# A change to a kernel

A Trainium2 kernel in Tile. Each change is traced through the code before it is run; then its result is given, and at the end why.

## The inputs

From the reference program:

~~~python
kernel_name = 'mk_gnn_resnorm_d1_gnn_r8_db2771'
_drawn_inputs = setup_inputs
def setup_inputs(seed: int=0):
    np.random.seed(seed)
    _w = jnp.asarray
    def _rec_inputs():
        import jax
        import jax.numpy as jnp
        _gk = jax.random.key(seed)
        x = -0.000202 + 1 * jax.random.normal(jax.random.fold_in(_gk, 1), (6250, 128), jnp.float32)
        _s = jax.random.randint(jax.random.fold_in(_gk, 2), (100000,), 0, 6250, jnp.int32)
        _d = jax.random.randint(jax.random.fold_in(_gk, 3), (100000,), 0, 6250, jnp.int32)
        _loop = jnp.arange(6250, dtype=jnp.int32)
        src = jnp.concatenate([_s, _d, _loop])
        dst = jnp.concatenate([_d, _s, _loop])
        _o = jnp.argsort(dst, stable=True)
        src = src[_o]
        dst = dst[_o]
        edge_attr_128 = -6.47781e-05 + 0.999943 * jax.random.normal(jax.random.fold_in(_gk, 11), (206250, 128), jnp.float32)
        return (x, src, dst, edge_attr_128)
    x, src, dst, edge_attr_128 = _rec_inputs()
    def _L0_gnn_setup():
        import jax, jax.numpy as jnp
        import numpy as np
        N_NODES = 6250
        N_EDGES = 200000
        DIM_H = 128
        N_HEADS = 8
        OUT_DIM = DIM_H // N_HEADS
        key = jax.random.key(seed)
        ks = jax.random.split(key, 7)
        scale = 1.0 / np.sqrt(DIM_H)
        return {'h': jax.random.normal(ks[0], (N_NODES, DIM_H), dtype=jnp.float32), 'edge_attr': jax.random.normal(ks[1], (N_EDGES, DIM_H), dtype=jnp.float32), 'WQ': jax.random.normal(ks[2], (DIM_H, DIM_H), dtype=jnp.float32) * scale, 'WK': jax.random.normal(ks[3], (DIM_H, DIM_H), dtype=jnp.float32) * scale, 'WV': jax.random.normal(ks[4], (DIM_H, DIM_H), dtype=jnp.float32) * scale, 'WE': jax.random.normal(ks[5], (DIM_H, DIM_H), dtype=jnp.float32) * scale, 'edge_index': jax.random.randint(ks[6], (2, N_EDGES), 0, N_NODES, dtype=jnp.int64)}
    _L0_gnn_all = _L0_gnn_setup()
    _L0_gnn_in = {k: v for k, v in _L0_gnn_all.items() if k in ('WQ', 'WK', 'WV', 'WE')}
    del _L0_gnn_all
    return {'x': x, 'src': src, 'dst': dst, 'edge_attr_128': edge_attr_128, 'L0_gnn_WQ': _L0_gnn_in['WQ'], 'L0_gnn_WK': _L0_gnn_in['WK'], 'L0_gnn_WV': _L0_gnn_in['WV'], 'L0_gnn_WE': _L0_gnn_in['WE']}
def setup_inputs(seed=0):
    import zlib
    import numpy as np
    out = dict(_drawn_inputs(seed))
    spreads = {}
    factors = {}
    for name, (base, spread) in spreads.items():
        noise = np.random.default_rng([zlib.crc32(name.encode()), seed]).standard_normal(out[name].shape)
        drawn = base * np.exp(spread * noise) if base else spread * noise
        out[name] = jnp.asarray(drawn.astype(out[name].dtype))
    for name, factor in factors.items():
        out[name] = (out[name] * factor).astype(out[name].dtype)
    return out
~~~

## The kernel

This version passes the check below.

~~~python
from contextlib import ExitStack
import concourse.bass as bass
import concourse.tile as tile
from concourse import mybir
from concourse.bass import ds
from concourse._compat import with_exitstack
F32 = mybir.dt.float32
I32 = mybir.dt.int32
BF16 = mybir.dt.bfloat16
U8 = mybir.dt.uint8
AF = mybir.ActivationFunctionType
ALU = mybir.AluOpType
AX = mybir.AxisListType
P = 128
N, E, D, H, DH = 6250, 206250, 128, 8, 16
NT = (E + P - 1) // P
EPAD = NT * P
B = 4
G = 4
HW = 64
HALF = 16
DRIFT = 24
LEFT, RIGHT = 1, 1
XC = LEFT + N + RIGHT
MW = D + H
CH = 8
GB = 13
XB = 12
LOCK = XB + 6
STEP = 3
GLEAD = 2
OHB = 3
TAIL = 8
NX = 7
LAST = NT - TAIL
QL = N // P
HEAD = 132
NG = (NT + G - 1) // G
AHEAD = 2
EB = 6
SLAG = 2
WT = 8
RC = 16
NJ = (NT + WT - 1) // WT
QW = 42
QP = 3
QROWS = QP * QW
QLOOK = 3
QREG = 16
COL0 = 26
COLP = (2,1)
COLN = 16
COLV = 64
COLL = 8
RING = 4096
MR = 3 * WT + 2
QR = 5
SUMS = 8
XT_AT = RING + P
NB = (N + P - 1) // P
def cut_batches():
    out, t = [], 0
    while t < NT:
        k = B
        if t >= NT - TAIL:
            k = 2 if NT - t > 3 else 1
        out.append(range(t, t + k))
        t += k
    return out
def column_tiles():
    batches = cut_batches()
    at = (COL0 + k * COLP[0] // COLP[1] for k in range(len(batches)))
    return [batches[b][-1] for b in at if b < len(batches) and batches[b][-1] < NT - TAIL - 4 * B]
def col_runs(v):
    n = len(column_tiles()) * (P - COLV, COLV)[v]
    return -(-n // (COLN * P))
def column_runs(srcT, v):
    import numpy as np
    cols = srcT.reshape(NT, P)[column_tiles()]
    cols = (cols[:, :P - COLV], cols[:, P - COLV:])[v].ravel()
    runs = np.zeros((col_runs(v) * P, COLN), cols.dtype)
    runs.ravel()[:len(cols)] = cols
    return np.ascontiguousarray(runs.reshape(col_runs(v), P, COLN).transpose(1, 0, 2).reshape(P, -1))
def pair_of(t):
    return (t // (2 * G), t // G % 2) if t < LAST else (NT, 1)
def pair_start(k):
    return (2 * k * G * N + NT // 2) // NT - DRIFT
def window_start(t):
    k, half = pair_of(t)
    return QL * P + HW if k == NT else pair_start(k) + HALF * half
def q_built(j):
    return min(NB, (j * N // NJ + 3 * P - 1) // P)
@with_exitstack
def edge_attention(ctx: ExitStack, tc: tile.TileContext, x, xT, srcT, srcA, srcV, dstT, dstB, dst0, bnd, loB, onB, onQ, eaT,
                   wq, wkv, we, out, kv, qtab, qs, relD, relO):
    nc = tc.nc
    cp = ctx.enter_context(tc.tile_pool(name="const", bufs=1))
    xz = cp.tile([P, XC, 2], F32, name="xz")
    xT_sb = xz[:, :, 0]
    C0 = min(NT, HEAD)
    src_sb = [cp.tile([P, C0], I32, name="src0"), cp.tile([P, max(1, NT - C0)], I32, name="src1")]
    nc.sync.dma_start(src_sb[0], srcT[:, :C0])
    wkv_sb = cp.tile([D, 2 * D], F32, name="wkv_sb")
    nc.scalar.dma_start(wkv_sb, wkv)
    wq_sb = cp.tile([D, D], F32, name="wq_sb")
    we_sb = cp.tile([D, D], F32, name="we_sb")
    nc.scalar.dma_start(we_sb, we)
    nc.scalar.dma_start(wq_sb, wq)
    steps5 = cp.tile([MR, WT * HW], BF16, name="steps5")
    steps_q = cp.tile([QR, QROWS], BF16, name="steps_q")
    nc.sync.dma_start(steps_q, onQ)
    nc.sync.dma_start(steps5, onB)
    ones = cp.tile([P, 1], F32, name="ones")
    nc.vector.memset(ones, 1.0)
    iota_f = cp.tile([P, P], F32, name="iota_f")
    shift = cp.tile([P, 3 * P], F32, name="shift")
    ident = cp.tile([P, P], F32, name="ident")
    onehots = [cp.tile([P, 2, B, P], F32, name=f"onehot{i}") for i in range(OHB)]
    cnt_i = cp.tile([1, 1], I32, name="cnt_i")
    batches = cut_batches()
    nbat = len(batches)
    col_batches = [t // B for t in column_tiles()]
    col_at = [cp.tile([P, col_runs(v), COLN], I32, name=f"col_at{v}") for v in range(2)]
    def src_col(t):
        return src_sb[0][:, t:t + 1] if t < C0 else src_sb[1][:, t - C0:t - C0 + 1]
    with ExitStack() as fast:
        ip = fast.enter_context(tc.tile_pool(name="init", bufs=1))
        ep = fast.enter_context(tc.tile_pool(name="edges", bufs=EB))
        cuts = [XC * i // NX for i in range(NX + 1)]
        for i, (a, b) in enumerate(zip(cuts, cuts[1:])):
            st = ep.tile([P, CH * P], F32, name="ea")
            nc.sync.dma_start(st[:, :b - a], xT[:, a:b])
            if i % 2:
                nc.vector.tensor_copy(xT_sb[:, a:b], st[:, :b - a])
            else:
                nc.scalar.copy(xT_sb[:, a:b], st[:, :b - a])
        lo_sb = ip.tile([P, 2, 2], I32, name="lo_sb")
        nc.scalar.dma_start(lo_sb, loB.rearrange("(g p) h -> p g h", p=P))
        io_i = ip.tile([P, 3 * P], I32, name="io_i")
        nc.gpsimd.iota(io_i, pattern=[[1, 3 * P]], base=-P, channel_multiplier=-1)
        io2 = ip.tile([P, P], I32, name="io2")
        nc.gpsimd.iota(io2, pattern=[[1, P]], base=0, channel_multiplier=0)
        nc.vector.tensor_scalar(shift[:HW], io_i[:HW], 0, None, op0=ALU.is_equal)
        nc.vector.tensor_scalar(shift[HW:], io_i[HW:], HALF - HW, None, op0=ALU.is_equal)
        nc.vector.tensor_scalar(ident, io_i[:, P:2 * P], 0, None, op0=ALU.is_equal)
        for h in range(2):
            for tl in onehots:
                nc.vector.memset(tl[:, h, :, HW - HW * h:P - HW * h], 0.0)
        nc.vector.tensor_copy(iota_f, io2)
        dB_sb = [ip.tile([P, WT * P], I32, name="dB_sb", bufs=1)]
        nc.scalar.dma_start(dB_sb[0][:min(P, NJ)], dstB[:min(P, NJ)])
        bnd_c = ip.tile([P, (NJ + P - 1) // P], I32, name="bnd_c")
        nc.scalar.dma_start(bnd_c, bnd[1:].rearrange("o (g p) -> p (o g)", p=P))
        starts = ip.tile([1, NJ], I32, name="starts")
        nc.scalar.dma_start(starts, dst0)
        bnd_r = ip.tile([1, NJ], I32, name="bnd_r")
        nc.scalar.dma_start(bnd_r, bnd[:1, :NJ])
        nc.vector.tensor_tensor(starts, starts, bnd_r, op=ALU.min)
        nc.vector.tensor_scalar(starts, starts, QP, None, op0=ALU.mult)
        third = ip.tile([P, 1], I32, name="third")
        nc.gpsimd.iota(third, pattern=[[0, 1]], base=0, channel_multiplier=21846)
        nc.vector.tensor_scalar(third, third, 16, None, op0=ALU.arith_shift_right)
        node = ip.tile([P, 1], F32, name="node")
        nc.vector.tensor_copy(node, third)
        cn = ip.tile([P, 16], F32, name="cn")
        nc.vector.memset(cn, 0.0)
        counts = []
        def count(rows, cl, vals, hi):
            nc.vector.tensor_scalar(cl, vals, 0.0, float(hi), op0=ALU.max, op1=ALU.min)
            nc.vector.tensor_tensor(cl, cl, vals, op=ALU.is_equal)
            nc.vector.tensor_reduce(cn[:rows, len(counts):len(counts) + 1], cl, axis=AX.X, op=ALU.add)
            counts.append(rows)
        counted = []
        def from_window(i):
            a, k = i * P, min(P, NJ - i * P)
            if i == len(dB_sb):
                dB_sb.append(ip.tile([P, WT * P], I32, name="dB_sb", bufs=1))
                nc.sync.dma_start(dB_sb[i][:k], dstB[a:a + k])
            d = dB_sb[i]
            w = ip.tile([P, 1], F32, name="wq0", bufs=2)
            nc.vector.tensor_tensor(w[:k], d[:k, :1], bnd_c[:k, i:i + 1], op=ALU.min)
            r = ip.tile([P, WT * P], BF16, name="relq", bufs=1)
            nc.vector.tensor_scalar(r[:k], d[:k], w[:k], None, op0=ALU.subtract)
            nc.sync.dma_start(relD[a:a + k, 0], r[:k])
            cl = ep.tile([P, CH * P], F32, name="ea")
            nc.vector.tensor_tensor(cl[:k], r[:k], r[:k], op=ALU.mult)
            r2 = ip.tile([P, WT * P], BF16, name="relq2", bufs=1)
            nc.scalar.copy(r2[:k], cl[:k])
            nc.sync.dma_start(relD[a:a + k, 1], r2[:k])
            v = ip.tile([P, WT * P], BF16, name="relv", bufs=1)
            nc.vector.tensor_tensor(v[:k], cl[:k], r2[:k], op=ALU.subtract)
            nc.sync.dma_start(relD[a:a + k, 2], v[:k])
            cl = ep.tile([P, CH * P], F32, name="ea")
            u = ip.tile([P, 2, WT * P], BF16, name="relo", bufs=1)
            nc.vector.tensor_tensor(u[:k, 0].rearrange("p (h e) -> p h e", h=2),
                                    d[:k].rearrange("p (h e) -> p h e", h=2),
                                    lo_sb[:k, i, :, None].to_broadcast([k, 2, WT * P // 2]), op=ALU.subtract)
            nc.sync.dma_start(relO[a:a + k, 0], u[:k, 0])
            nc.vector.tensor_tensor(cl[:k], u[:k, 0], u[:k, 0], op=ALU.mult)
            v = ip.tile([P, WT * P], BF16, name="relv", bufs=1)
            nc.scalar.copy(u[:k, 1], cl[:k])
            nc.sync.dma_start(relO[a:a + k, 1], u[:k, 1])
            nc.vector.tensor_tensor(v[:k], cl[:k], u[:k, 1], op=ALU.subtract)
            nc.sync.dma_start(relO[a:a + k, 2], v[:k])
            counted.append((k, u, r))
        def count_window():
            k, u, r = counted.pop(0)
            cl = ep.tile([P, CH * P], F32, name="ea")
            count(k, cl[:k], r[:k], QW - 1)
            count(k, cl[:k], u[:k, 0], HW - 1)
        def late_loads():
            if NT > C0:
                nc.sync.dma_start(src_sb[1], srcT[:, C0:])
        def count_inside():
            nc.vector.tensor_reduce(cn[:, :1], cn, axis=AX.X, op=ALU.add)
            pc = psT.tile([1, 1], F32, name="pc", tag="oT")
            nc.tensor.matmul(pc, cn[:, :1], ones, start=True, stop=True)
            nc.vector.tensor_copy(cnt_i, pc)
        gp = fast.enter_context(tc.tile_pool(name="gather", bufs=GB))
        wp = fast.enter_context(tc.tile_pool(name="work", bufs=3))
        sp = fast.enter_context(tc.tile_pool(name="sums", bufs=7))
        psE = fast.enter_context(tc.tile_pool(name="psE", bufs=1, space=bass.MemoryType.PSUM))
        psQ = fast.enter_context(tc.tile_pool(name="psQ", bufs=1, space=bass.MemoryType.PSUM))
        psT = fast.enter_context(tc.tile_pool(name="psT", bufs=2, space=bass.MemoryType.PSUM))
        psA = fast.enter_context(tc.tile_pool(name="psA", bufs=2, space=bass.MemoryType.PSUM))
        psX = fast.enter_context(tc.tile_pool(name="psX", bufs=1, space=bass.MemoryType.PSUM))
        psM = fast.enter_context(tc.tile_pool(name="psM", bufs=1, space=bass.MemoryType.PSUM))
        rows5 = [cp.tile([MR, P], BF16, name=f"rows5{i}") for i in range(3)]
        for tl in rows5:
            nc.vector.memset(tl, 1.0)
        exp_p = psX.tile([P, 2, B, H], F32, name="exp_p")
        def pair_bank(i, name, shape):
            pool, tag = ((psE, "eps"), (psT, "oT"), (psQ, "qps"), (psT, "oT"))[i % 4]
            return pool.tile(shape, F32, name=name, tag=tag)
        KB = 4
        def table(b0):
            st = ep.tile([P, CH * P], F32, name="ea").rearrange("p (k f) -> p k f", k=KB)
            blocks = range(b0, min(NB, b0 + KB))
            for b in blocks:
                n = min(P, N - b * P)
                ps = pair_bank(b, "kvacc", [P, 2 * D])
                made = nc.tensor.matmul(ps[:n], xT_sb[:, LEFT + b * P:LEFT + b * P + n], wkv_sb,
                                        start=True, stop=True)
                if b % 2:
                    nc.vector.tensor_copy(st[:n, b - b0, :], ps[:n])
                else:
                    nc.scalar.copy(st[:n, b - b0, :], ps[:n])
            full = [b for b in blocks if (b + 1) * P <= N]
            if full:
                nc.sync.dma_start(
                    kv[b0 * P:(b0 + len(full)) * P].rearrange("(b p) f -> p b f", p=P),
                    st[:, :len(full), :])
            if len(full) < len(blocks):
                b = blocks[-1]
                nc.sync.dma_start(kv[b * P:N], st[:N - b * P, b - b0, :])
            return made
        manual = []
        xbs, stores, norms, pending, ready, finished, loaded_x = {}, [], [], [], [], [], set()
        built, qwork, loaded, regs, rels = [], [], {}, [], {}
        def q_rows(q):
            n = min(P, N - q * P)
            ps = psT.tile([P, D], F32, name="qrows", tag="oT")
            nc.tensor.matmul(ps[:n], xT_sb[:, LEFT + q * P:LEFT + q * P + n], wq_sb, start=True, stop=True)
            yield ps
            st = wp.tile([P, QP, D], BF16, name="qst", bufs=2)
            r1 = wp.tile([P, D], F32, name="qr1", bufs=2)
            yield nc.vector.tensor_copy(st[:n, 0, :], ps[:n])
            yield nc.vector.tensor_tensor(r1[:n], ps[:n], st[:n, 0, :], op=ALU.subtract)
            yield nc.vector.tensor_copy(st[:n, 1, :], r1[:n])
            yield nc.vector.tensor_tensor(st[:n, 2, :], r1[:n], st[:n, 1, :], op=ALU.subtract)
            nc.sync.dma_start(qs[q * P * QP:(q * P + n) * QP].rearrange("(p s) f -> p s f", s=QP), st[:n])
            built.append(q)
        def build_q(until, now):
            while qwork or (now and len(built) < until):
                if not qwork:
                    qwork.append(q_rows(len(built)))
                if next(qwork[0], None) is None:
                    qwork.pop()
                if not now:
                    break
        def load_q(j):
            if j >= NJ or j in loaded:
                return
            if j % QREG == 0:
                regs[:] = nc.values_load_multi_w_load_instructions(
                    starts[0:1, j:min(NJ, j + QREG)], engines=(mybir.EngineType.SP,),
                    min_val=0, max_val=(N - QW) * QP,
                    skip_runtime_bounds_check_because="starts are bounded by bnd")[1]
            loaded[j] = wp.tile([QROWS, D], BF16, name="qw", bufs=QLOOK + 2)
            nc.sync.dma_start(loaded[j], qs[ds(regs[j % QREG], QROWS), :])
        rows_q = [cp.tile([QR, WT * P], BF16, name=f"rows_q{i}") for i in range(3)]
        for tl in rows_q:
            nc.vector.memset(tl, 1.0)
        def load_rel(c):
            if c < NJ and c not in rels:
                rels[c] = rows_q[c % 3]
                nc.sync.dma_start(rels[c][:3], relD[c])
        chunks, aggs, sums, st8, expanded = {}, {}, {}, {}, {}
        ohs, ohTs = {}, {}
        def load_chunk(c):
            if c in chunks or c * CH >= NT:
                return
            n = min(CH, NT - c * CH) * P
            tl = ep.tile([P, CH * P], F32, name="ea")
            nc.sync.dma_start(tl[:, :n], eaT[:, c * CH * P:c * CH * P + n])
            chunks[c] = tl
        def ea_tiles(t, n):
            load_chunk(t // CH)
            j = t % CH * P
            return chunks[t // CH][:, j:j + n * P]
        def lag(b):
            return max(STEP, 12 - (b - LOCK) // 16)
        col_tiles, xz_bytes = {}, xz.rearrange("p n z -> p (n z)").bitcast(U8)
        used = [0]
        copied, projected = [0, 0], []
        share = [P - COLV, COLV]
        ahead, read, at_hand = [[], []], [0, 0], [None, None]
        def addresses(v):
            while len(ahead[v]) < 2 and read[v] < len(col_batches) * share[v]:
                r = read[v] // COLN
                read[v] += COLN
                ahead[v].append(nc.values_load_multi_w_load_instructions(
                    col_at[v][r % P:r % P + 1, r // P],
                    engines=((mybir.EngineType.Activation, mybir.EngineType.DVE)[v],),
                    min_val=XT_AT + 8 * LEFT - 4, max_val=XT_AT + 8 * (LEFT + N - 1),
                    skip_runtime_bounds_check_because="edges name nodes")[1])
        def column(at, n, dt):
            at = at.with_bounds(min_val=XT_AT + 8 * LEFT - 4, max_val=XT_AT + 8 * (LEFT + N - 1),
                                guaranteed_mod_val=0, out_of_modulus=4)
            return xz_bytes[:, ds(at - XT_AT, n)].bitcast(dt)
        def due(b, v, part):
            n = int((b + part - 1 - COL0 + COLL) * COLP[1] * share[v] / COLP[0] + 1e-6) // (1 + v) * (1 + v)
            return min(n, len(col_batches) * share[v])
        def copy(v):
            c, (k, i) = copied[v] % COLN, divmod(copied[v], share[v])
            if c == 0:
                addresses(v)
                at_hand[v] = ahead[v].pop(0)
            copied[v] += 1 + v
            if k not in col_tiles:
                col_tiles[k] = wp.tile([P, P], F32, name="xcol", bufs=6)
            to, at = col_tiles[k], at_hand[v]
            if v:
                i += share[0]
                nc.vector.tensor_tensor(to.bitcast(I32)[:, i:i + 2], column(at[c], 8, I32),
                                        column(at[c + 1], 8, I32), op=ALU.bitwise_or)
            else:
                nc.scalar.copy(to[:, i:i + 1], column(at[c], 4, F32))
        def columns(b, part=1.0):
            while copied[0] < due(b, 0, part):
                copy(0)
        def run(b, part):
            if due(b, 1, part) - copied[1] >= COLN // 2:
                for i in range(COLN // 2):
                    if i == COLN // 4:
                        yield
                    if copied[1] < len(col_batches) * share[1]:
                        copy(1)
        def project_columns(b):
            if b not in col_batches:
                return
            g = gathered[b]
            k = col_batches.index(b)
            pk = psT.tile([P, 2 * D], F32, name="colkv", tag="oT")
            nc.tensor.matmul(pk, col_tiles.pop(k), wkv_sb, start=True, stop=True)
            projected.append((g, pk))
        def place_columns():
            while projected:
                g, pk = projected.pop()
                nc.scalar.copy(g[:, B - 1, :], pk)
        def gather(b, made=None):
            rows, f = (x, D) if b < XB else (kv, 2 * D)
            g = gp.tile([P, B, 2 * D], F32, name="kvrows")
            for i, t in enumerate(batches[b]):
                if b in col_batches and i == B - 1:
                    continue
                k = min(P, (E - t * P + 63) // 64 * 64)
                if k < P:
                    nc.vector.memset(g[k:, i, :], 0.0)
                ins = nc.gpsimd.indirect_dma_start(
                    out=g[:k, i, :f], out_offset=None, in_=rows,
                    in_offset=bass.IndirectOffsetOnAxis(ap=src_col(t)[:k], axis=0))
                if i == 0 and b >= LOCK:
                    made = expanded[b - lag(b)]
                if i == 0 and made is not None:
                    tc.add_manual_dep(ins.ins, made.ins.name,
                                      mybir.DependencyInfo(mybir.DependencyClass.Sync, mybir.DependencyReason.DATA),
                                      reason="gathers keep to TensorE's pace")
            return g
        def project(g, n):
            pt = psT.tile([P, B, P], F32, name="xtps", tag="oT")
            for i in range(n):
                nc.tensor.transpose(pt[:, i, :], g[:, i, :D], ident)
            xgT = wp.tile([P, B, P], F32, name="xgT", tag="kq", bufs=2)
            nc.scalar.copy(xgT[:, :n], pt[:, :n])
            for i in range(0, n, 2):
                k = min(2, n - i)
                pk = pair_bank(i // 2, "kvps", [P, 2, 2 * D])
                for j in range(k):
                    nc.tensor.matmul(pk[:, j, :], xgT[:, i + j, :], wkv_sb, start=True, stop=True)
                nc.scalar.copy(g[:, i:i + k, :], pk[:, :k, :])
        def pairs(b):
            return 2 if b % 2 == 0 and b + 1 < nbat and batches[b + 1][-1] < LAST else 1
        def load_rows(c):
            if c < NJ and c not in rows_in:
                rows_in.add(c)
                nc.sync.dma_start(rows5[c % 3][:3 * WT], relO[c].rearrange("r (t e) -> (r t) e", t=WT))
        marks, rows_in = {}, set()
        def stage_0(b):
            if b in ohs:
                return
            t0, n, k = batches[b][0], len(batches[b]), pairs(b)
            m = psT.tile([P, 2 * B, HW], F32, name="marks", tag="oT")
            n_ = n if k == 1 else 2 * B
            i0 = t0 % WT
            nc.tensor.matmul(m[:, :n_].rearrange("p t w -> p (t w)"), rows5[t0 // WT % 3],
                             steps5[:, i0 * HW:(i0 + n_) * HW], start=True, stop=True)
            oh = onehots[used[0] % OHB]
            used[0] += 1
            h = pair_of(t0)[1]
            for i in range(k):
                ohs[b + i] = oh[:, h + i]
            marks[b] = m, oh, h, n, k
        def mark(b):
            if b not in marks:
                return
            m, oh, h, n, k = marks.pop(b)
            base = oh[:, h, :n, HW * h:HW * h + HW]
            if k == 2:
                (p_, *dims) = [list(x) for x in base.ap]
                base = bass.AP(tensor=base.tensor, offset=base.offset, ap=[p_, [B * P + HW, 2], *dims])
                m = m.rearrange("p (k b) w -> p k b w", k=2)
            else:
                m = m[:, :n]
            nc.scalar.activation(base, m, AF.Relu)
        marks_t = {}
        def stage_0t(b):
            if b in marks_t or b in ohTs:
                return
            t0, n = batches[b][0], len(batches[b])
            m = psM.tile([QROWS, B * P], F32, name="marks_t")
            for i in range(0, n * P, WT * P - t0 % WT * P):
                e0 = (t0 * P + i) % (WT * P)
                w = min(n * P - i, WT * P - e0)
                nc.tensor.matmul(m[:, i:i + w], steps_q, rels[(t0 * P + i) // (WT * P)][:, e0:e0 + w], start=True, stop=True)
            marks_t[b] = m, n
        def mark_t(b):
            if b not in marks_t:
                return
            m, n = marks_t.pop(b)
            ohTs[b] = wp.tile([QROWS, B * P], BF16, name="onehotT", bufs=4)
            nc.scalar.activation(ohTs[b][:, :n * P], m[:, :n * P], AF.Relu)
        def stage_a(b, g):
            t0, n = batches[b][0], len(batches[b])
            if b < XB:
                project(g, n)
            ohT = ohTs.pop(b)
            pq = psQ.tile([P, B, D], F32, name="qps")
            for i in range(n):
                expanded[b] = nc.tensor.matmul(pq[:, i, :], ohT[:, i * P:i * P + P], loaded[t0 // WT],
                                               start=True, stop=True)
            pe = psE.tile([P, B, D], F32, name="eps")
            ea = ea_tiles(t0, n)
            for i in range(n):
                nc.tensor.matmul(pe[:, i, :], ea[:, i * P:i * P + P], we_sb, start=True, stop=True)
            st8[b] = [n, g, pq, pe]
        def products(b):
            n, g, pq, pe = st8[b]
            t0 = wp.tile([P, B, D], F32, name="kq", bufs=2)
            nc.vector.tensor_tensor(t0[:, :n], g[:, :n, :D], pq[:, :n], op=ALU.mult)
            yield
            nc.vector.tensor_tensor(t0[:, :n], t0[:, :n], pe[:, :n], op=ALU.mult)
            st8[b] = [n, g, t0]
        def group(b):
            a = b - b % 2
            return [a, a + 1] if pairs(a) == 2 else [b]
        scored, weighed = {}, {}
        def scores(b):
            n, g, t0 = st8[b]
            a = group(b)[0]
            if a == b:
                scored[a] = wp.tile([P, 2, B, H], F32, name="sc", bufs=2)
            nc.vector.tensor_reduce(scored[a][:, b - a, :n], t0[:, :n].rearrange("p b (h d) -> p b h d", h=H),
                                    axis=AX.X, op=ALU.add)
            st8[b] = [n, g]
            yield
            if group(b)[-1] == b:
                sc = scored[a] if a < b else scored[a][:, 0, :n]
                nc.vector.tensor_scalar(sc, sc, -20.0, 20.0, op0=ALU.max, op1=ALU.min)
        def weigh(b):
            a = group(b)[0]
            if group(b)[-1] != b:
                return
            n, sc = st8[b][0], scored.pop(a)
            m = wp.tile([P, 2, B, MW], F32, name="msg", bufs=2)
            if a < b:
                nc.scalar.activation(exp_p, sc, AF.Exp, scale=0.25)
                nc.scalar.activation(m[:, :, :, D:], sc, AF.Exp, scale=0.25)
            else:
                nc.scalar.activation(exp_p[:, b % 2, :n], sc[:, 0, :n], AF.Exp, scale=0.25)
                nc.scalar.activation(m[:, 0, :n, D:], sc[:, 0, :n], AF.Exp, scale=0.25)
            for u in group(b):
                weighed[u] = m[:, u - a]
        def windows(q):
            return [(k, pair_start(k) - q * P) for k in range(min(NT, LAST + 2 * G - 1) // (2 * G))
                    if -HW - HALF < pair_start(k) - q * P < P]
        def add_windows(ps, q, first, stop):
            parts = windows(q)
            for i, (k, s) in enumerate(parts):
                nc.tensor.matmul(ps, shift[:, P - s:2 * P - s], sums[k // 2][:, k % 2],
                                 start=first and i == 0, stop=stop and i == len(parts) - 1)
        fins = {}
        def finish(q):
            ps = psT.tile([P, MW], F32, name="finps", tag="oT")
            add_windows(ps, q, True, True)
            if q % 2 == 0:
                fins[q] = sp.tile([P, 2, MW], F32, name="fin", bufs=2)
            fin = fins[q - q % 2]
            nc.scalar.copy(fin[:, q % 2], ps)
            if q % 2:
                q -= 1
                pending.append(layernorm(nc, sp, fins.pop(q), xbs.pop(q), out, q, 2, stores))
        def messages(b):
            n, g = st8[b]
            nc.vector.tensor_tensor(
                weighed[b][:, :n, :D].rearrange("p b (h d) -> p b h d", h=H),
                g[:, :n, D:].rearrange("p b (h d) -> p b h d", h=H),
                exp_p[:, b % 2, :n, :, None].to_broadcast([P, n, H, DH]), op=ALU.mult)
        def stage_c(b):
            n, m, oh = st8.pop(b)[0], weighed.pop(b), ohs.pop(b)
            for i in range(n):
                t = batches[b][i]
                k, half = pair_of(t)
                q = t * N // NT // P
                if q % 2 == 0 and q < NB and q not in loaded_x:
                    loaded_x.add(q)
                    xbs[q] = load_x(nc, sp, x, q, min(2, NB - q))
                final = k == NT
                u = k if final else k // 2
                first = u not in aggs
                if first:
                    aggs[u] = psA.tile([P, 2, MW], F32, name="agg")
                    if final:
                        add_windows(aggs[u][:, 0], QL, True, False)
                tail = k == NT if t == NT - 1 else pair_of(t + 1)[0] != k
                nc.tensor.matmul(aggs[u][:, 0 if final else k % 2], oh[:, i, :], m[:, i, :],
                                 start=not final and t % (2 * G) == 0, stop=tail)
                if tail and final:
                    norms.extend(late + pending)
                    late.clear()
                    pending.clear()
                    while norms:
                        fill()
                    norms.append(layernorm(nc, sp, aggs.pop(u)[:, :1], xbs.pop(QL), out, QL, 1, stores))
                elif tail and (k % 2 == 1 or t == LAST - 1):
                    sums[u] = sp.tile([P, 2, MW], F32, name="sum", bufs=SUMS)
                    nc.scalar.copy(sums[u][:, :k % 2 + 1], aggs.pop(u)[:, :k % 2 + 1])
                    while len(finished) < QL and all(v // 2 <= u for v, _ in windows(len(finished))):
                        ready.append(len(finished))
                        finished.append(u)
        gathered = {b: gather(b) for b in range(2)}
        for b0 in range(0, NB, KB):
            made = table(b0)
            if b0 < 4 * KB:
                a = XC * b0 // (4 * KB)
                nc.vector.memset(xz[:, a:XC * (b0 + KB) // (4 * KB), 1], 0.0)
            if b0 == 2 * KB:
                load_chunk(0)
            for b in range(len(gathered), min(XB, nbat)):
                if (b - 2 if b < 5 else b) * KB > b0:
                    break
                gathered[b] = gather(b, made=made)
        assert len(gathered) == min(XB, nbat)
        from_window(0)
        build_q(q_built(QLOOK + 2), True)
        for v in range(2):
            nc.sync.dma_start(col_at[v], (srcA, srcV)[v].rearrange("p (r c) -> p r c", c=COLN))
            nc.vector.tensor_scalar(col_at[v], col_at[v], 8, XT_AT + 8 * LEFT, op0=ALU.mult, op1=ALU.add)
        odd = col_at[1].rearrange("p r (c z) -> p (r c) z", z=2)[:, :, 1]
        nc.vector.tensor_scalar(odd, odd, 4, None, op0=ALU.subtract)
        load_rel(0)
        load_rel(1)
        load_rows(0)
        load_rows(1)
        for j in range(QLOOK):
            load_q(j)
        def fill(rows=True):
            if qwork and rows:
                build_q(0, False)
            elif norms and next(norms[0], None) is None:
                norms.pop(0)
        held, late = [], []
        for b in range(nbat + 5):
            on = b < nbat
            if b >= XB and not manual:
                manual.append(fast.enter_context(tc.manual_schedule()))
            held += [(b + SLAG, store) for store in stores]
            stores.clear()
            if held and (held[0][0] <= b or b >= nbat):
                held.pop(0)[1]()
            if b < nbat:
                load_chunk(batches[b][0] // CH + EB - 3)
                if batches[b][0] % WT == 0:
                    load_rows(batches[b][0] // WT + 1)
                    load_rel(batches[b][0] // WT + 2)
                load_q(batches[b][0] // WT + QLOOK)
                g = gathered.pop(b)
                if b == min(XB, nbat - 1):
                    late_loads()
                if b == 14:
                    from_window(1)
                if b == 12:
                    count_window()
                if b == 24:
                    count_window()
                if b == 0:
                    for u in range(min(2, nbat)):
                        stage_0t(u)
                        mark_t(u)
                stage_a(b, g)
                if b + GLEAD < nbat and b + GLEAD not in gathered:
                    gathered[b + GLEAD] = gather(b + GLEAD)
            norms.extend(late)
            late[:] = pending
            pending.clear()
            if b >= nbat:
                norms.extend(late)
                late.clear()
            made = products(b - 1) if 0 <= b - 1 < nbat else iter(())
            summed = scores(b - 2) if 0 <= b - 2 < nbat else iter(())
            next(made, None)
            for _ in run(b, 0.5) if on else ():
                fill(False)
            fill(False)
            next(made, None)
            next(summed, None)
            for _ in run(b, 1.0) if on else ():
                fill()
            fill()
            fill()
            next(summed, None)
            if 0 <= b - 4 < nbat:
                messages(b - 4)
            if 0 <= b - 2 < nbat:
                weigh(b - 2)
            while qwork and b > XB:
                build_q(0, False)
            place_columns()
            if 0 <= b - 2 < nbat:
                stage_0(b - 2)
            if b + 2 < nbat:
                stage_0t(b + 2)
            if b < nbat:
                columns(b)
            mark(b - 2)
            if b + 2 < nbat:
                mark_t(b + 2)
            for _ in range(len(ready) if b >= nbat - 2 else 1):
                if ready:
                    finish(ready.pop(0))
            if b == min(60, nbat):
                count_inside()
            if 0 <= b - 4 < nbat:
                stage_c(b - 4)
            if b < nbat:
                project_columns(b + GLEAD)
                build_q(q_built(min(NJ - 1, batches[b][0] // WT + QLOOK + 2)), True)
                if not qwork and len(built) < q_built(
                        min(NJ - 1, batches[min(nbat - 1, b + 3)][0] // WT + QLOOK + 2)):
                    qwork.append(q_rows(len(built)))
                    next(qwork[0])
            if b == min(80, nbat + 1):
                inside = nc.values_load(cnt_i[0:1, 0:1], min_val=0, max_val=2 * EPAD,
                                        skip_runtime_bounds_check_because="two counts of EPAD edges")
        assert not ready and len(finished) == QL
        norms.extend(late + pending)
        while norms:
            fill()
        for store in [f for _, f in held] + stores:
            store()
    with tc.If(inside != 2 * E):
        any_order(tc, x, xT_sb, srcT, dstT, eaT, wq_sb, we_sb, iota_f, out, kv, qtab)
@with_exitstack
def any_order(ctx, tc, x, xT_sb, srcT, dstT, eaT, wq_sb, we_sb, iota_f, out, kv, qtab):
    nc = tc.nc
    ap = ctx.enter_context(tc.tile_pool(name="any", bufs=1))
    lp = ctx.enter_context(tc.tile_pool(name="anyl", bufs=2))
    ps1 = ctx.enter_context(tc.tile_pool(name="anyps", bufs=2, space=bass.MemoryType.PSUM))
    for b in range(NB):
        n = min(P, N - b * P)
        ps = ps1.tile([P, D], F32, name="qtps")
        nc.tensor.matmul(ps[:n], xT_sb[:, LEFT + b * P:LEFT + b * P + n], wq_sb, start=True, stop=True)
        st = lp.tile([P, D], F32, name="qts")
        nc.scalar.copy(st[:n], ps[:n])
        nc.sync.dma_start(qtab[b * P:b * P + n], st[:n])
    acc = ap.tile([P, NB, MW], F32, name="acc")
    nc.vector.memset(acc, 0.0)
    with tc.For_i(0, NT, 1) as t:
        ea = lp.tile([P, P], F32, name="aea")
        nc.sync.dma_start(ea, eaT[:, ds(t * P, P)])
        si = lp.tile([P, 1], I32, name="asi")
        nc.sync.dma_start(si, srcT[:, ds(t, 1)])
        di = lp.tile([P, 1], I32, name="adi")
        nc.sync.dma_start(di, dstT[:, ds(t, 1)])
        df = lp.tile([P, 1], F32, name="adf")
        nc.vector.tensor_copy(df, di)
        qi = lp.tile([P, 1], I32, name="aqi")
        nc.vector.tensor_scalar(qi, df, 0.0, None, op0=ALU.max)
        g = lp.tile([P, 2 * D], F32, name="ag")
        nc.gpsimd.indirect_dma_start(out=g[:], out_offset=None, in_=kv,
                                     in_offset=bass.IndirectOffsetOnAxis(ap=si[:, 0:1], axis=0))
        gq = lp.tile([P, D], F32, name="agq")
        nc.gpsimd.indirect_dma_start(out=gq[:], out_offset=None, in_=qtab,
                                     in_offset=bass.IndirectOffsetOnAxis(ap=qi[:, 0:1], axis=0))
        pe = ps1.tile([P, D], F32, name="aeps")
        nc.tensor.matmul(pe, ea, we_sb, start=True, stop=True)
        nc.vector.tensor_tensor(gq, gq, g[:, :D], op=ALU.mult)
        nc.vector.tensor_tensor(gq, gq, pe, op=ALU.mult)
        sc = lp.tile([P, H], F32, name="asc")
        nc.vector.tensor_reduce(sc, gq.rearrange("p (h d) -> p h d", h=H), axis=AX.X, op=ALU.add)
        nc.vector.tensor_scalar(sc, sc, -20.0, 20.0, op0=ALU.max, op1=ALU.min)
        m = lp.tile([P, MW], F32, name="amsg")
        nc.scalar.activation(m[:, D:], sc, AF.Exp, scale=0.25)
        nc.vector.tensor_tensor(m[:, :D].rearrange("p (h d) -> p h d", h=H),
                                g[:, D:].rearrange("p (h d) -> p h d", h=H),
                                m[:, D:, None].to_broadcast([P, H, DH]), op=ALU.mult)
        dq = lp.tile([P, NB], F32, name="adq")
        nc.vector.tensor_scalar(dq, iota_f[:, :NB], -float(P), df, op0=ALU.mult, op1=ALU.add)
        oh = lp.tile([P, NB, P], F32, name="aoh", bufs=1)
        nc.vector.tensor_tensor(oh, iota_f[:, None, :].to_broadcast([P, NB, P]),
                                dq[:, :, None].to_broadcast([P, NB, P]), op=ALU.is_equal)
        for b0 in range(0, NB, 3):
            k = min(3, NB - b0)
            pa = ps1.tile([P, 3, MW], F32, name="aagg")
            for b in range(k):
                nc.tensor.matmul(pa[:, b, :], oh[:, b0 + b, :], m, start=True, stop=True)
            nc.vector.tensor_tensor(acc[:, b0:b0 + k, :], acc[:, b0:b0 + k, :], pa[:, :k, :], op=ALU.add)
    for b in range(NB):
        stores = []
        for _ in layernorm(nc, lp, acc[:, b:b + 1, :], load_x(nc, lp, x, b, 1), out, b, 1, stores):
            pass
        stores[0]()
def load_x(nc, sp, x, q, k):
    n = min(P, N - q * P)
    xb = sp.tile([P, k, D], F32, name="xb", bufs=2)
    nc.sync.dma_start(xb[:n], x[q * P:q * P + (k - 1) * P + n].rearrange("(b p) f -> p b f", p=n))
    return xb
def layernorm(nc, sp, agg, xb, out, q, k, stores):
    n = min(P, N - q * P)
    def new(name, *w):
        return sp.tile([P, k, *w], F32, name=name, bufs=2)
    rz, h, st, mv, v, y, vh, w = (new(*a) for a in (
        ("rz", H), ("h", D), ("st", 6), ("mv", 2), ("v", 1), ("y", 1), ("vh", 1), ("w", 1)))
    vec = nc.vector
    yield vec.tensor_scalar(rz[:n], agg[:n, :, D:], 1e-6, None, op0=ALU.add)
    yield vec.reciprocal(rz[:n], rz[:n])
    yield vec.tensor_tensor(h[:n].rearrange("p b (h d) -> p b h d", h=H),
                            agg[:n, :, :D].rearrange("p b (h d) -> p b h d", h=H),
                            rz[:n, :, :, None].to_broadcast([n, k, H, DH]), op=ALU.mult)
    yield vec.tensor_tensor(h[:n], h[:n], xb[:n], op=ALU.add)
    for i in range(k):
        yield vec.bn_stats(st[:n, i], h[:n, i])
    for i in range(k):
        yield vec.bn_aggr(mv[:n, i], st[:n, i])
    yield vec.tensor_scalar(v[:n], mv[:n, :, 1:2], 1e-5, None, op0=ALU.add)
    yield vec.tensor_scalar(y[:n].bitcast(I32), v[:n].bitcast(I32), -0.5, float(0x5F3759DF),
                            op0=ALU.mult, op1=ALU.add)
    yield vec.tensor_scalar(vh[:n], v[:n], -0.5, None, op0=ALU.mult)
    for _ in range(3):
        yield vec.tensor_tensor(w[:n], y[:n], y[:n], op=ALU.mult)
        yield vec.tensor_tensor(w[:n], w[:n], vh[:n], op=ALU.mult)
        yield vec.scalar_tensor_tensor(y[:n], w[:n], 1.5, y[:n], op0=ALU.add, op1=ALU.mult)
    for i in range(k):
        yield vec.tensor_scalar(h[:n, i], h[:n, i], mv[:n, i, 0:1], y[:n, i], op0=ALU.subtract, op1=ALU.mult)
    stores.append(lambda: nc.sync.dma_start(
        out[q * P:q * P + (k - 1) * P + n].rearrange("(b p) f -> p b f", p=n), h[:n]))
def on_rows():
    import ml_dtypes
    import numpy as np
    j = np.arange(HW, dtype=np.float32)
    c = 1 - j * j
    hi = c.astype(ml_dtypes.bfloat16)
    rows = np.zeros((3 * WT + 2, WT, HW), ml_dtypes.bfloat16)
    for t in range(WT):
        rows[t, t], rows[WT + t, t], rows[2 * WT + t, t] = 2 * j, -1, -1
    rows[3 * WT], rows[3 * WT + 1] = hi, c - hi.astype(np.float32)
    return rows.reshape(-1, WT * HW)
def on_rows_q():
    import ml_dtypes
    import numpy as np
    j = (np.arange(QROWS) // QP).astype(np.float32)
    c = 1 - j * j
    hi = c.astype(ml_dtypes.bfloat16)
    return np.stack([2 * j, -np.ones_like(j), -np.ones_like(j), hi.astype(np.float32),
                     c - hi.astype(np.float32)]).astype(ml_dtypes.bfloat16)
def kernel(x, src, dst, edge_attr_128, L0_gnn_WQ, L0_gnn_WK, L0_gnn_WV, L0_gnn_WE):
    import numpy as np
    import concourse.bacc as bacc
    from concourse.bass_utils import run_bass_kernel_spmd
    x = np.ascontiguousarray(x)
    src, dst, ea = np.asarray(src), np.asarray(dst), np.asarray(edge_attr_128)
    xT = np.zeros((D, XC), x.dtype)
    xT[:, LEFT:LEFT + N] = x.T
    srcT = np.zeros(EPAD, src.dtype)
    srcT[:E] = src
    dstT = np.full(EPAD, -1, dst.dtype)
    dstT[:E] = dst
    eaT = np.zeros((D, EPAD), ea.dtype)
    eaT[:, :E] = ea.T
    arrays = {
        "x": x,
        "xT": xT,
        "srcT": np.ascontiguousarray(srcT.reshape(NT, P).T),
        "srcA": column_runs(srcT, 0),
        "srcV": column_runs(srcT, 1),
        "dstT": np.ascontiguousarray(dstT.reshape(NT, P).T),
        "dstB": np.concatenate([dstT, np.full(NJ * WT * P - EPAD, -1, dst.dtype)]).reshape(NJ, WT * P),
        "dst0": np.ascontiguousarray(dstT[None, ::WT * P]),
        "bnd": np.broadcast_to(
            np.array([min(N, P * q_built(j)) - QW for j in range((NJ + P - 1) // P * P)], np.int32),
            (2, (NJ + P - 1) // P * P)).copy(),
        "loB": np.array([window_start(min(g, NG - 1) * G) for g in range((NJ + P - 1) // P * P * 2)],
                        np.int32).reshape(-1, 2),
        "onB": on_rows(),
        "onQ": on_rows_q(),
        "eaT": eaT,
        "wq": np.ascontiguousarray(L0_gnn_WQ),
        "wkv": np.ascontiguousarray(np.concatenate([np.asarray(L0_gnn_WK), np.asarray(L0_gnn_WV)], 1)),
        "we": np.ascontiguousarray(L0_gnn_WE),
    }
    nc = bacc.Bacc("TRN2", target_bir_lowering=False, num_devices=1, dynamic_dma_scratch_size=RING)
    args = {k: nc.dram_tensor(k, a.shape, mybir.dt.from_np(a.dtype), kind="ExternalInput").ap()
            for k, a in arrays.items()}
    args["out"] = nc.dram_tensor("out", (N, D), F32, kind="ExternalOutput").ap()
    args["kv"] = nc.dram_tensor("kv", (N, 2 * D), F32, kind="Internal").ap()
    args["qs"] = nc.dram_tensor("qs", (N * QP, D), BF16, kind="Internal").ap()
    args["relO"] = nc.dram_tensor("relO", (NJ, 3, WT * P), BF16, kind="Internal").ap()
    args["relD"] = nc.dram_tensor("relD", (NJ, 3, WT * P), BF16, kind="Internal").ap()
    args["qtab"] = nc.dram_tensor("qtab", (N, D), F32, kind="Internal").ap()
    with tile.TileContext(nc) as tc:
        edge_attention(tc, **args)
    r = run_bass_kernel_spmd(nc, [arrays], core_ids=[0])
    return r.results[0]["out"]
~~~

## The check

Each version is built for the chip and then run in the instruction-level simulator with its race detector on. The run must end, and the outputs must be finite and agree with the reference within bounds. A version can fail by a data race, a semaphore race, a deadlock, NaN or inf, wrong values, a read of memory that it has not written, or a refusal by the build. The simulator fills memory that was never written with NaN and refuses most reads of bytes that still belong to an earlier tile. Tile gives a tile its slot at its first write; tiles of one tag take their slots in the order in which the code first writes them, while other ready work may be reordered; a deadlock over slots is found when the kernel is built.

## Change 1, to the kernel above

~~~diff
--- before.py
+++ after.py
@@ -48,9 +48,9 @@
 QLOOK = 3
 QREG = 16
 COL0 = 26
-COLP = (2,1)
+COLP = (11,5)
 COLN = 16
-COLV = 64
+COLV = 70
 COLL = 8
 RING = 4096
 MR = 3 * WT + 2
@@ -228,7 +228,7 @@
         rows5 = [cp.tile([MR, P], BF16, name=f"rows5{i}") for i in range(3)]
         for tl in rows5:
             nc.vector.memset(tl, 1.0)
-        exp_p = psX.tile([P, 2, B, H], F32, name="exp_p")
+        exp_p = psX.tile([P, B, H], F32, name="exp_p")
         def pair_bank(i, name, shape):
             pool, tag = ((psE, "eps"), (psT, "oT"), (psQ, "qps"), (psT, "oT"))[i % 4]
             return pool.tile(shape, F32, name=name, tag=tag)
@@ -350,7 +350,8 @@
             while copied[0] < due(b, 0, part):
                 copy(0)
         def run(b, part):
-            if due(b, 1, part) - copied[1] >= COLN // 2:
+            left = due(b, 1, part) - copied[1]
+            if left >= COLN // 2 or 0 < left == len(col_batches) * share[1] - copied[1]:
                 for i in range(COLN // 2):
                     if i == COLN // 4:
                         yield
@@ -471,36 +472,20 @@
             yield
             nc.vector.tensor_tensor(t0[:, :n], t0[:, :n], pe[:, :n], op=ALU.mult)
             st8[b] = [n, g, t0]
-        def group(b):
-            a = b - b % 2
-            return [a, a + 1] if pairs(a) == 2 else [b]
-        scored, weighed = {}, {}
         def scores(b):
             n, g, t0 = st8[b]
-            a = group(b)[0]
-            if a == b:
-                scored[a] = wp.tile([P, 2, B, H], F32, name="sc", bufs=2)
-            nc.vector.tensor_reduce(scored[a][:, b - a, :n], t0[:, :n].rearrange("p b (h d) -> p b h d", h=H),
+            sc = wp.tile([P, B, H], F32, name="sc")
+            nc.vector.tensor_reduce(sc[:, :n], t0[:, :n].rearrange("p b (h d) -> p b h d", h=H),
                                     axis=AX.X, op=ALU.add)
-            st8[b] = [n, g]
             yield
-            if group(b)[-1] == b:
-                sc = scored[a] if a < b else scored[a][:, 0, :n]
-                nc.vector.tensor_scalar(sc, sc, -20.0, 20.0, op0=ALU.max, op1=ALU.min)
+            nc.vector.tensor_scalar(sc[:, :n], sc[:, :n], -20.0, 20.0, op0=ALU.max, op1=ALU.min)
+            st8[b] = [n, g, sc]
         def weigh(b):
-            a = group(b)[0]
-            if group(b)[-1] != b:
-                return
-            n, sc = st8[b][0], scored.pop(a)
-            m = wp.tile([P, 2, B, MW], F32, name="msg", bufs=2)
-            if a < b:
-                nc.scalar.activation(exp_p, sc, AF.Exp, scale=0.25)
-                nc.scalar.activation(m[:, :, :, D:], sc, AF.Exp, scale=0.25)
-            else:
-                nc.scalar.activation(exp_p[:, b % 2, :n], sc[:, 0, :n], AF.Exp, scale=0.25)
-                nc.scalar.activation(m[:, 0, :n, D:], sc[:, 0, :n], AF.Exp, scale=0.25)
-            for u in group(b):
-                weighed[u] = m[:, u - a]
+            n, g, sc = st8[b]
+            nc.scalar.activation(exp_p[:, :n], sc[:, :n], AF.Exp, scale=0.25)
+            m = wp.tile([P, B, MW], F32, name="msg")
+            nc.scalar.activation(m[:, :n, D:], sc[:, :n], AF.Exp, scale=0.25)
+            st8[b] = [n, g, m]
         def windows(q):
             return [(k, pair_start(k) - q * P) for k in range(min(NT, LAST + 2 * G - 1) // (2 * G))
                     if -HW - HALF < pair_start(k) - q * P < P]
@@ -521,13 +506,13 @@
                 q -= 1
                 pending.append(layernorm(nc, sp, fins.pop(q), xbs.pop(q), out, q, 2, stores))
         def messages(b):
-            n, g = st8[b]
+            n, g, m = st8[b]
             nc.vector.tensor_tensor(
-                weighed[b][:, :n, :D].rearrange("p b (h d) -> p b h d", h=H),
+                m[:, :n, :D].rearrange("p b (h d) -> p b h d", h=H),
                 g[:, :n, D:].rearrange("p b (h d) -> p b h d", h=H),
-                exp_p[:, b % 2, :n, :, None].to_broadcast([P, n, H, DH]), op=ALU.mult)
+                exp_p[:, :n, :, None].to_broadcast([P, n, H, DH]), op=ALU.mult)
         def stage_c(b):
-            n, m, oh = st8.pop(b)[0], weighed.pop(b), ohs.pop(b)
+            (n, g, m), oh = st8.pop(b), ohs.pop(b)
             for i in range(n):
                 t = batches[b][i]
                 k, half = pair_of(t)
@@ -590,7 +575,7 @@
             elif norms and next(norms[0], None) is None:
                 norms.pop(0)
         held, late = [], []
-        for b in range(nbat + 5):
+        for b in range(nbat + 4):
             on = b < nbat
             if b >= XB and not manual:
                 manual.append(fast.enter_context(tc.manual_schedule()))
@@ -639,20 +624,20 @@
             fill()
             fill()
             next(summed, None)
-            if 0 <= b - 4 < nbat:
-                messages(b - 4)
+            if 0 <= b - 3 < nbat:
+                messages(b - 3)
             if 0 <= b - 2 < nbat:
                 weigh(b - 2)
             while qwork and b > XB:
                 build_q(0, False)
             place_columns()
-            if 0 <= b - 2 < nbat:
-                stage_0(b - 2)
+            if 0 <= b - 1 < nbat:
+                stage_0(b - 1)
             if b + 2 < nbat:
                 stage_0t(b + 2)
             if b < nbat:
                 columns(b)
-            mark(b - 2)
+            mark(b - 1)
             if b + 2 < nbat:
                 mark_t(b + 2)
             for _ in range(len(ready) if b >= nbat - 2 else 1):
@@ -660,8 +645,8 @@
                     finish(ready.pop(0))
             if b == min(60, nbat):
                 count_inside()
-            if 0 <= b - 4 < nbat:
-                stage_c(b - 4)
+            if 0 <= b - 3 < nbat:
+                stage_c(b - 3)
             if b < nbat:
                 project_columns(b + GLEAD)
                 build_q(q_built(min(NJ - 1, batches[b][0] // WT + QLOOK + 2)), True)
~~~

### Trace

1. Hunks in order.
- `COLP` (2,1)→(11,5), `COLV` 64→70: changes `column_tiles`, `col_runs`, `col_at` shapes, `share`=[58,70], `due`.
- `exp_p` in psX: [P,2,B,H]→[P,B,H].
- `run`: a tail clause for the last VectorE columns.
- `group`, `scored`, `weighed` removed; "sc" and "msg" become per-batch tiles, pool default bufs=3.
- `messages`, `stage_c` take `m` from `st8`.
- Loop to `nbat + 4`; `messages`, `stage_c` at b-3; `stage_0`, `mark` at b-1.

2. Counts. NT=1612, LAST=1604. Batches 0..400 have four tiles; then 1604-5, 1606-7, 1608-9, 1610, 1611; nbat=406. Column batches are 26+11k//5: 26, 28, 30, 32, 34, 37, ... The condition 4b+3<1588 gives b≤396, so k≤168 (26+369=395; k=169 gives 397). K=169. Totals: ScalarE 169·58=9802, VectorE 169·70=11830. `col_runs` = 5 and 6; the largest r read is 9801//16=612<640 and 11829//16=739<768. Runs are padded with zeros, so padded addresses name node 0, inside the bounds.

3. Column indexing. `copy(1)` advances by 2; share 70 is even, so `i` is even and a pair never straddles a tile; `c` is even, so `at[c + 1]` is within the 16 addresses. Flat parity matches `odd`. After `i += share[0]`, i runs 58..126, writing up to column 127. ScalarE writes columns 0..57. The host split `cols[:, :P - COLV]`, `cols[:, P - COLV:]` matches.

4. Is `col_tiles[k]` complete before `project_columns` pops it? For batch B=26+⌊2.2k⌋ the pop happens at the end of iteration b=B-2, where b+part-1-18 = B-20 = 6+⌊2.2k⌋ ≥ 5.2+2.2k.
- ScalarE: due = int((b-18)·58·5/11) ≥ (k+2.36)·58, above (k+1)·58. `columns(b)` precedes the pop and copies all that is due.
- VectorE: due grows 31.8 per iteration, 15.9 per call of `run`. A call makes 8 copies, 16 columns, when left≥8. Iteration 19: part 0.5 due int(15.9)=15→14, copied 16; part 1 due 30, left 14, copied 32. Iteration 20: due 46→48, due 62→64. Capacity 16 exceeds 15.9, so after each call copied ≥ due-6. At the pop, due ≥ (k+2.36)·70-2, far above (k+1)·70+6.
- k=0: pop at b=24, due int(6·31.8)=190 ≥ 70.

5. The tail. 11830 = 739·16+6. With copied=11824 left is at most 6, under 8, so the old test would skip these columns. The new clause `0 < left == len(col_batches) * share[1] - copied[1]` fires once due is capped at 11830, which needs (b+part-19)≥371.8, iteration 390 at part 1 (372·31.82=11836). Three copies run, then the guard `copied[1] < ...` stops. The last pop is at b=393. Tile 168 is whole.

6. "xcol" slots, bufs=6. Tile k is first written when progress (b-18)/2.2 passes k (VectorE up to 10 columns ahead), b≈18+2.2k; it is popped at 24+⌊2.2k⌋. About three or four live tiles, under six.

7. Gaps of 2 or 3 between column batches: `project_columns(b + GLEAD)` reads `gathered[b+2]`, made earlier in the same iteration; `place_columns` writes `g[:, 3]` in iteration B-1; `products(B)` reads it in B+1. The "oT" order changes with parity. Each oT tile's reader (among them `place_columns`, `mark`, the `finish` copy, the `q_rows` steps drained by `while qwork and b > XB`) is traced in its own iteration or early in the next. `colkv` and `qrows` made at the end of iteration b hold both slots; in b+1 both are read before `stage_0` writes `marks`. No cycle arises.

8. `st8` flow for batch x. Iteration x: [n,g,pq,pe]. Iteration x+1: the second `next(made)` sets [n,g,t0]. Iteration x+2: the first `next(summed)` reduces, the second clamps and sets [n,g,sc]; `weigh` follows and sets [n,g,m]. Iteration x+3: `messages`, then `stage_c` pops. Every unpack has three items.

9. Can the single `exp_p` be overwritten before it is read? In iteration b the code traces `messages(b - 3)` before `weigh(b - 2)`. The value read was written by `weigh(b-3)` in iteration b-1, with the same n. Tile's access tracking orders the ScalarE write after the VectorE read and serializes both engines on that bank. The Trainium skill, "PSUM — Partial Sum Buffer", allows VectorE one PSUM tensor input: `exp_p` is the only one, and the ScalarE write is fp32. `tc.manual_schedule()` is unchanged; its body is not printed.

10. Slots. "sc": written and read within one iteration. "msg": written in x+2, last read by `stage_c` in x+3, two live of three. "kq" is unchanged. Bytes: msg 2·4352=8704 → 3·2176=6528; sc 512 → 384; `col_at` 768 → 704. Space shrinks. "kvrows" is freed one iteration earlier.

11. One-hots, OHB=3. `stage_0(x)` and `mark(x)` for even x run in iteration x+1 and fill `ohs[x]`, `ohs[x+1]`; odd x returns by `if b in ohs`, since the pop comes at x+3. Reads occur in x+3 and x+4. The buffer is reused three pairs later, at x+7. Tail: pairs(400)=1 as batches[401][-1]=1605≥1604; singles 400..405 are marked in iterations 401..406 and read in 403..408. Pair 398 (marked 399, read 401 and 402): next uses are 400, 401, then 402 reuses its buffer in iteration 403, after 402. Single 400 is read in 403; batch 403 reuses its buffer in 404. Single 401 is read in 404, reused in 405. Each overwrite follows the read.

12. Does `stage_0` at b-1 read `rows5` correctly? Chunk c+1 is loaded at iteration 2c; `stage_0(2c)` runs at 2c+1 and reads `rows5[c%3]`, loaded at 2c-2. Its overwrite by chunk c+3 comes at 2c+4. Tail: batch 400 (t=1600) loads chunk 201; batch 404 asks for 202≥NJ=202, skipped. Batch 404 (t0=1608... corrected: batch 403 starts at 1608, 404 at 1610). Batch 403 uses chunk 201, loaded at iteration 400. `relO` rows ≥128 come from `from_window(1)` at b=14, long before.

13. Loop end. The last b is 409; `stage_c(405)` runs at 408. The last sums arise in `stage_c(400)` at iteration 403 (t=1603); block 47, the last in `ready`, is finished in iteration 403, before the final block at t=1611. The first final tile (batch 401, iteration 404) calls `add_windows`, with those sums present. Relative to `stage_c`, `finish` and `xbs` keep their order: "sum" and "xb" lifetimes are unchanged in mid-loop, and the final block drains `late + pending`. `xbs[48]` loads at t≈1586, iteration 399; block pair 46/47 is finished soon after its windows close, with the same offsets as before.

14. Weighing. No fault was found in column coverage, slots or buffer reuse. The riskiest new access is the single `exp_p`, closed by `messages(b - 3)` standing before `weigh(b - 2)`; next is the last column tile, closed by the new clause in `run`. A residual risk lies in slot order under the manual schedule with the shifted parity. The version should pass.

Verdict before the run: it passes the check (chance of passing: 85 in 100).

### Result

The version passed the check. It also gave the right result on a Trainium2 chip.

## Why change 1 passed

A near version read memory that it had not written, or went out of bounds:

~~~text
RuntimeError: Attempt to read data for sbuf tensor xcol_80821 (id: 3014) accessed memory that's potentially conflicting with
  - xcol_78016 (line 341, id: 2923)
~~~

From that version to this one:

~~~diff
--- before.py
+++ after.py
@@ -351,5 +351,6 @@
                 copy(0)
         def run(b, part):
-            if due(b, 1, part) - copied[1] >= COLN // 2:
+            left = due(b, 1, part) - copied[1]
+            if left >= COLN // 2 or 0 < left == len(col_batches) * share[1] - copied[1]:
                 for i in range(COLN // 2):
                     if i == COLN // 4:
~~~

The weak place was the end of VectorE's column copies. `column_tiles` gives 169 tiles, and with `COLV = 70` VectorE owes 169·70 = 11830 = 739·16+6 columns. One call of `run` copies 16, and the old test started a call only when `due(b, 1, part) - copied[1] >= COLN // 2`. At 11824 copied, with `due` capped at 11830, 6 remain, so that test never fires again.

Columns 122 to 127 of the last "xcol" tile stay unwritten, and `nc.tensor.matmul(pk, col_tiles.pop(k), wkv_sb, ...)` reads all 128. The near version's message names two "xcol" tiles, xcol_80821 and xcol_78016. The first is likely tile 168, the second an earlier holder of its slot. The count comes from the code; the refusal to read bytes still belonging to an earlier tile comes from the message.

The clause `0 < left == len(col_batches) * share[1] - copied[1]` closes it. It fires in iteration 390 at part 1.0, three copies finish VectorE's share of the tile, and the pop follows in iteration 393. The original kernel was protected by its total, 186·64 = 744·16, which leaves no remainder.

On a chip the near version would likely project stale columns into the K and V rows of six edges (not run).

The trace in hindsight. Step 5 decided it: the remainder of 6, the clause firing in iteration 390 and the pop in 393 all recount correctly. Step 14 ranked the single `exp_p` above this tail, which is where the near version broke.

Step 12 is false in "batch 404 asks for 202": batch 403, starting at 1608, asks; batch 404 starts at 1610 and loads nothing. Step 13's "t≈1586" is t=1585, still iteration 399. Step 4's bounds on `due` omit its cap at the total: for tiles 167 and 168 VectorE's `due` at the pop is 11830, below (k+2.36)·70-2, and for tile 168 it only equals (k+1)·70, a gap that step 5 closes. Step 6's lead of "up to 10 columns" is at most 8, and step 8's "Every unpack has three items" is false for `products`, which unpacks four.

Step 9 mentioned `tc.manual_schedule()`, whose body is not printed, only as unchanged; step 13 leaned on "the same offsets as before". The pass settles the doubt over slot order under the manual schedule.

To carry over. When a change alters the size of a share that is copied in fixed bursts behind a minimum-backlog test, compute the total modulo the burst. Check that some line copies a remainder below the threshold before the last tile is read whole.
